# A change to a kernel

A Trainium2 kernel in raw Bass. Each change is traced through the code before it is run; then its result is given, and at the end why.

## The inputs

From the reference program:

~~~python
kernel_name = 'mk_macaron_d1_jaxref_r8_c07d61'
~~~

The reference program's inputs, by name, type and shape:

~~~text
L0_attn_resid: float32 [4, 1024, 128]
L0_attn_norm_w: float32 [128]
L0_attn_skip_w: float32 [256, 128]
L0_attn_in_w: float32 [256, 128]
L0_attn_conv_w: float32 [256, 4]
L0_attn_conv_b: float32 [256]
L0_attn_wd1: float32 [64, 256]
L0_attn_wd2: float32 [256, 64]
L0_attn_wd2_b: float32 [256]
L0_attn_wb: float32 [16, 256]
L0_attn_wc: float32 [16, 256]
L0_attn_A_log: float32 [256, 16]
L0_attn_W_D: float32 [256]
L0_attn_out_w: float32 [128, 256]
L0_ffn_centroids: float32 [8, 128]
L0_ffn_gamma: float32 [8, 128]
L0_ffn_beta: float32 [8, 128]
L0_ffn_W1: float32 [8, 512, 128]
L0_ffn_b1: float32 [8, 512]
L0_ffn_W2: float32 [8, 128, 512]
L0_ffn_b2: float32 [8, 128]
~~~

## The kernel

This version passes the check below. Parts that the changes do not touch are left out, as marked.

~~~python
from contextlib import ExitStack
import concourse.bass as bass
from concourse import mybir
ALU = mybir.AluOpType
ACT = mybir.ActivationFunctionType
F32 = mybir.dt.float32
BF16 = mybir.dt.bfloat16
I32 = mybir.dt.int32
AX = mybir.AxisListType.X
P = 128
D = 128
E = 8
F = 512
FC = F // P
TOK = 4096
NT = TOK // P
ST = NT + E - 1
WR = 3
XR = 12
YR = 12
AHEAD = 8
PK = F + FC * D + FC + 2 + D
O_W2, O_B1 = F, F + FC * D
O_G, O_B, O_B2 = O_B1 + FC, O_B1 + FC + 1, O_B1 + FC + 2
EPS = 1e-5
H2 = 2
NS = 16
R = 64
TAPS = 4
C = 512
CT = C // P
NCH = TOK // C
HIST = 4
LOOPS = (NCH - 4) // 2
U = 6
assert NT % 4 == 0 and XR % U == 0 and YR % U == 0
def lin(i, k, c):
    if isinstance(i, tuple):
        reg, a, b = i
        return reg * (a * k) + (b * k + c)
    return k * i + c
def wait(eng, sem, value):
    if not isinstance(value, int) or value > 0:
        eng.wait_ge(sem, value)
def at(i, size, off=0, n=None):
    n = size if n is None else n
    v = lin(i, size, off)
    return slice(v, v + n) if isinstance(v, int) else bass.ds(v, n)
def uses(r, ring):
    return -(-(ST - r) // ring)
def build(nc, a, out):
    with ExitStack() as ctx:
        def sb(name, shape, dt=F32):
            return ctx.enter_context(nc.sbuf_tensor(name, shape, dt))
        def ps(name, shape):
            return ctx.enter_context(nc.psum_tensor(name, shape, F32))
        def sem(name):
            return ctx.enter_context(nc.semaphore(name))
        X = sb("X", [P, NT, D])
        wall = sb("wall", [P, E, PK])
        centT = sb("centT", [D, E])
        DA, HB, HC = 4 * H2 * C, 4 * H2 * C, 4 * H2 * C
        XHN, WCN, YSN, XSN = NT * D, WR * PK, YR * D, XR * D
# ... lines 64 to 129 left out
        out_wT = sb("out_wT", [P, H2, D])
        xr = sb("xr", [P, CT, D])
        xrT = sb("xrT", [D, 2, HIST + C])
        cst = sb("cst", [P, CT, 6])
        cmom = sb("cmom", [P, 4, CT])
        csm = sb("csm", [P, 11, CT])
        xc = sb("xc", [P, 2, H2, C])
        sg = sb("sg", [P, 2, H2, C])
# ... lines 138 to 167 left out
        rows_d = nc.dram_tensor("normed_rows", [TOK, D], F32, kind="Internal").ap()
        res_d = nc.dram_tensor("results", [TOK + ST * P, D], F32, kind="Internal").ap()
# ... lines 170 to 188 left out
        s_sc = sem("scores_done")
        s_z = sem("alpha_arg_ready")
        s_ez = sem("alpha_exp_done")
        s_oh = sem("onehot_ready")
        s_rank = sem("ranks_done")
        s_place = sem("place_onehots_ready")
        s_inv = sem("slots_turned_round")
        s_idx = sem("indices_ready")
        s_xs = [sem(f"gathered{i}") for i in range(XR)]
        s_xt = sem("sorted_transposed")
        s_xsT = sem("sortedT_copied")
        s_wc = sem("weights_current")
        s_h = sem("hidden_done")
        s_ra = sem("relu_act_done")
        s_rd = sem("relu_dve_done")
        s_y = sem("result_done")
        s_ys = sem("result_copied")
        s_yst = [sem(f"scattered{i}") for i in range(YR)]
        s_g = [sem(f"results_loaded{i}") for i in range(NT // 4)]
        s_x1 = sem("ffn_residual_added")
        s_out = sem("output_stored")
        s_cln = sem("m_variances_ready")
        s_cl = sem("m_logs_ready")
        s_cr = sem("m_rstd_ready")
        s_nb = sem("m_scale_bias_ready")
        s_xr = sem("m_normed_ready")
        s_u0 = sem("m_transposed")
        s_xrT = sem("m_normedT_copied")
        s_hist = sem("m_history_copied")
        s_conv = sem("m_conv_done")
        s_skip = sem("m_skip_done")
        s_xc = sem("m_x_ready")
        s_sg = sem("m_gate_ready")
        s_rbc = sem("m_dtrank_bc_done")
        s_dtc = sem("m_dtrank_copied")
        s_hi = sem("m_bc_high_part")
        s_split = sem("m_bc_split")
        s_zz = sem("m_dtarg_done")
        s_abs = sem("m_dtarg_abs")
        s_ex = sem("m_softplus_exp")
        s_sp = sem("m_softplus_log")
        s_rz = sem("m_dtarg_relu")
        s_dt = sem("m_dt_ready")
        s_u = sem("m_dtx_ready")
        s_b = sem("m_b_broadcast")
        s_c = sem("m_c_broadcast")
        s_cs = sem("m_c_copied")
        s_dA = sem("m_decay_ready")
        s_bu = sem("m_dtxb_ready")
        s_scan = sem("m_scanned")
        s_car = sem("m_carry_saved")
        s_hc = sem("m_hc_ready")
        s_acc = sem("m_summed")
        s_yg = sem("m_y_read")
        s_gate = sem("m_gated")
        s_o = sem("m_projected")
        s_x2 = sem("m_residual_added")
        s_own2 = sem("m_norm_chain")
        s_own3 = sem("m_split_chain")
        block = ctx.enter_context(nc.Block())
        @block.sync
        def _(sp):
            for g in range(NT // 4):
                sp.dma_start(X[:, 4 * g:4 * g + 4, :], x_v[:, 4 * g:4 * g + 4, :]).then_inc(s_x[g], 16)
            sp.dma_start(centT[:, :], a["centT"]).then_inc(s_cent, 16)
            for dst, src in ((par, "par"), (in_wT, "in_wT"), (skip_wT, "skip_wT"), (wd2T, "wd2T")):
                sp.dma_start(dst[:, :], a[src]).then_inc(s_par, 16)
            for dst, src in ((wrbcT, "wrbcT"), (out_wT, "out_wT")):
                sp.dma_start(dst[:, :, :], a[src]).then_inc(s_par, 16)
            sp.dma_start(cw[:, :, :], a["conv_wT"].partition_broadcast(P)).then_inc(s_par, 16)
            for f in range(2):
                for g in range(NT // 4):
                    sp.wait_ge(s_xh, NT * f + 4 * (g + 1))
                    sp.dma_start(rows_v[:, 4 * g:4 * g + 4, :], xh[:, 4 * g:4 * g + 4, :]).then_inc(s_rows, 16)
                if f == 0:
                    sp.dma_start(wall[:, :, 0:O_B2], a["experts"]).then_inc(s_w, 16)
                    sp.dma_start(wall[:, :, O_B2:PK], a["b2"].partition_broadcast(P)).then_inc(s_w, 16)
                for r in range(YR):
                    sp.wait_ge(s_yst[r], 16 * uses(r, YR) * (f + 1))
                for g in range(NT // 4):
                    sp.dma_start(back[:, 4 * g:4 * g + 4, :], res_v[:, 4 * g:4 * g + 4, :]).then_inc(s_g[g], 16)
            for g in range(NT // 4):
                sp.wait_ge(s_x1, NT + 4 * (g + 1))
                sp.dma_start(out_v[:, 4 * g:4 * g + 4, :], X[:, 4 * g:4 * g + 4, :]).then_inc(s_out, 16)
            sp.wait_ge(s_out, 16 * NT // 4)
        @block.gpsimd
        def _(pool):
            pool.memset(ident[:, :], 0.0).then_inc(s_pc, 1)
            pool.memset(upper[:, :], 0.0).then_inc(s_pc, 1)
            pool.memset(ones_b[:, :], 1.0).then_inc(s_pc, 1)
            pool.memset(ones_f[:, :], 1.0).then_inc(s_pc, 1)
            pool.memset(xrT[:, 0, 0:HIST], 0.0).then_inc(s_pc, 1)
            pool.wait_ge(s_pc, 5)
            pool.affine_select(out=ident[:, :], in_=ident[:, :], compare_op=ALU.not_equal, fill=1.0,
                               base=0, pattern=[[-1, P]], channel_multiplier=1).then_inc(s_pc, 1)
            pool.affine_select(out=upper[:, :], in_=upper[:, :], compare_op=ALU.is_ge, fill=1.0,
                               base=0, pattern=[[-1, P]], channel_multiplier=1).then_inc(s_pc, 1)
            pool.iota(desc[:, :], pattern=[[-1, E]], base=E, channel_multiplier=0,
                      allow_small_or_imprecise_dtypes=True).then_inc(s_pc, 1)
            for con, n, step, base, mult in ((jcon, ST, 1, 0, 0), (placecon, P, 1, 0, 0), (tcon, NT, 1, 0, 0),
                                             (pcon, 1, 0, 1, 1), (sparecon, ST, P, TOK + 1, 1)):
                pool.iota(con[:, :], pattern=[[step, n]], base=base, channel_multiplier=mult,
                          allow_small_or_imprecise_dtypes=True).then_inc(s_pc, 1)
            def route(f):
                pool.wait_ge(s_rows, 16 * (NT // 4) * (f + 1))
                pool.wait_ge(s_idx, f + 1)
                def gather(j):
                    r = j % XR
                    wait(pool, s_xt, ST * f + j - XR + 1)
                    pool.indirect_dma_start(xs[:, r, :], None, rows_d,
                                            bass.IndirectOffsetOnAxis(ap=gidx[:, j:j + 1], axis=0)
                                            ).then_inc(s_xs[r], 16)
                def scatter(j):
                    r = j % YR
                    pool.wait_ge(s_ys, ST * f + j + 1)
                    pool.indirect_dma_start(res_d, bass.IndirectOffsetOnAxis(ap=sidx[:, j:j + 1], axis=0),
                                            ys[:, r, :], None).then_inc(s_yst[r], 16)
# ... lines 306 to 311 left out
            def dtx(p, par_):
                wait(pool, s_dt, lin(p, 2, 2))
                wait(pool, s_xc, lin(p, 2, 2))
                pool.tensor_tensor(u[:, par_], dt[:, par_], xc[:, par_], ALU.mult).then_inc(s_u, 1)
            def gate(o, par_):
                wait(pool, s_yg, lin(o, 2, 2))
                wait(pool, s_sg, lin(o, 2, 2))
                pool.tensor_tensor(yg[:, :, :], yg[:, :, :], sg[:, par_], ALU.mult).then_inc(s_gate, 1)
            def window(g, par_, post, prep):
                for n in range(NS):
                    wait(pool, s_scan, lin(g, 2 * NS, 2 * n + 2))
                    wait(pool, s_cs, lin(g, NS, n + 1))
                    wait(pool, s_acc, lin(g, 2 * NS, 2 * (n - 4) + 2))
                    pool.tensor_tensor(hc[:, n % 4], hb[:, n % 4],
                                       cs[:, n % 4].unsqueeze(1).broadcast_to([P, H2, C]),
                                       ALU.mult).then_inc(s_hc, 1)
                    if n == 3 and post is not None:
                        gate(post, 1 - par_)
                    if n == 13 and prep is not None:
                        dtx(prep, 1 - par_)
            route(0)
# ... lines 333 to 339 left out
            gate(NCH - 1, 1)
            route(1)
        @block.scalar
        def _(act):
            nc.scalar.preload_act_table_set("natural_log_exp_and_others")
            def ffn(f):
                act.wait_ge(s_lnin, f + 1)
                nc.scalar.activation(lnl[:, :, :], lnin[:, :, :], ACT.Ln).then_inc(s_lnl, 1)
                act.wait_ge(s_lnl, f + 1)
                nc.scalar.activation(rst[:, :, :], lnl[:, :, :], ACT.Exp, scale=-0.5).then_inc(s_rst, 1)
                for g in range(NT // 4):
                    act.wait_ge(s_trA, NT // 4 * f + g + 1)
                    if g >= 2:
                        act.wait_ge(s_sc, NT // 4 * f + g - 1)
                    nc.scalar.activation(ftT[:, g % 2], tr_ps[g % 2][:, :], ACT.Copy).then_inc(s_ftT, 1)
                if f == 0:
                    act.wait_ge(s_par, 16 * 7)
                    nc.scalar.activation(expA[:, :], alog, ACT.Exp).then_inc(s_ea, 1)
                act.wait_ge(s_z, f + 1)
                nc.scalar.activation(eal[:, :], zal[:, :], ACT.Exp, scale=-1.0).then_inc(s_ez, 1)
                def tile(j, s):
                    wait(act, s_xt, lin(j, 1, ST * f + 1))
                    wait(act, s_wc, lin(j, 1, ST * f + 1))
                    wait(act, s_h, lin(j, 1, ST * f - 2))
                    nc.scalar.activation(xsT[:, s % WR], xt_ps[s % 2], ACT.Identity,
                                         scale=wcur[:, s % WR, O_G:O_G + 1],
                                         bias=wcur[:, s % WR, O_B:O_B + 1]).then_inc(s_xsT, 1)
                def relu(j, s):
                    wait(act, s_h, lin(j, 1, ST * f + 1))
                    wait(act, s_y, lin(j, 1, ST * f - 2))
                    for c in (0, 1):
                        nc.scalar.activation(hT[:, s % WR, c], ha_ps[s % 2][:, P * c:P * c + P], ACT.Relu,
                                             bias=wcur[:, s % WR, O_B1 + c:O_B1 + c + 1]).then_inc(s_ra, 1)
                tile(0, 0)
                for j in range(U):
                    tile(j + 1, j + 1)
                    relu(j, j)
                with act.Fori(1, ST // U) as i:
                    for s in range(U):
                        tile((i, U, s + 1), s + 1)
                        relu((i, U, s), s)
                for j in range(ST // U * U, ST):
                    if j + 1 < ST:
                        tile(j + 1, j + 1)
                    relu(j, j)
            def prep_norm(p):
                wait(act, s_cln, lin(p, 1, 1))
                nc.scalar.activation(csm[:, 2:4, :], csm[:, 0:2, :], ACT.Ln).then_inc(s_cl, 1)
                wait(act, s_cl, lin(p, 1, 1))
                nc.scalar.activation(csm[:, 4:6, :], csm[:, 2:4, :], ACT.Exp, scale=-0.5).then_inc(s_cr, 1)
            def prep_xr(p):
                wait(act, s_nb, lin(p, 1, 1))
                wait(act, s_u0, lin(p, 1, 0))
                for k in range(CT):
                    ins = nc.scalar.activation(xr[:, k, :], X[:, at(p, CT, k, 1), :].rearrange("p o d -> p (o d)"),
                                               ACT.Identity, scale=csm[:, 7, k:k + 1], bias=csm[:, 10, k:k + 1])
                ins.then_inc(s_xr, 1)
            def prep_xrT(p, q):
                wait(act, s_u0, lin(p, 1, 1))
                nc.scalar.activation(xrT[:, q, HIST:HIST + C], w_ps[0][:, :], ACT.Copy).then_inc(s_xrT, 1)
                if q == 1:
                    nc.scalar.activation(xrT[:, 1, 0:HIST], xrT[:, 0, C:C + HIST], ACT.Copy).then_inc(s_hist, 1)
            def prep_silu(p, q):
                for h in range(H2):
                    wait(act, s_conv, lin(p, 2, h + 1))
                    wait(act, s_yg, lin(p, 2, -2))
                    nc.scalar.activation(xc[:, q, h], w_ps[1 - h][:, :], ACT.Silu,
                                         bias=conv_b[:, h:h + 1]).then_inc(s_xc, 1)
                for h in range(H2):
                    wait(act, s_skip, lin(p, 2, h + 1))
                    wait(act, s_gate, lin(p, 1, -1))
                    nc.scalar.activation(sg[:, q, h], w_ps[1 - h][:, :], ACT.Silu).then_inc(s_sg, 1)
                nc.scalar.preload_act_table_set("natural_log_exp_and_others")
            def prep_rbc(p, q):
                wait(act, s_rbc, lin(p, 1, 1))
                wait(act, s_zz, lin(p, 2, 0))
                nc.scalar.activation(bcs[64:128, q], w_ps[0][64:128, :], ACT.Copy).then_inc(s_hi, 1)
                nc.scalar.activation(dtr[:, :], w_ps[0][0:R, :], ACT.Copy).then_inc(s_dtc, 1)
            def prep_softplus(p):
                for h in range(H2):
                    wait(act, s_zz, lin(p, 2, h + 1))
                    wait(act, s_dt, lin(p, 2, h - 1))
                    nc.scalar.activation(sp_t[:, h], w_ps[h][:, :], ACT.Abs,
                                         bias=wd2_b[:, h:h + 1]).then_inc(s_abs, 1)
                for h in range(H2):
                    wait(act, s_abs, lin(p, 2, h + 1))
                    nc.scalar.activation(sp_t[:, h], sp_t[:, h], ACT.Exp, scale=-1.0).then_inc(s_ex, 1)
                for h in range(H2):
                    wait(act, s_ex, lin(p, 2, h + 1))
                    nc.scalar.activation(sp_t[:, h], sp_t[:, h], ACT.Ln, bias=1.0).then_inc(s_sp, 1)
            def decay(g, q, n):
                if n == 0:
                    wait(act, s_dt, lin(g, 2, 2))
                wait(act, s_scan, lin(g, 2 * NS, 2 * (n - 4) + 2))
                for h in range(H2):
                    nc.scalar.activation(dA[:, n % 4, h], dt[:, q, h], ACT.Exp,
                                         scale=negA[:, h * NS + n:h * NS + n + 1]).then_inc(s_dA, 1)
            def copy_c(g, n):
                wait(act, s_c, lin(g, NS, n + 1))
                wait(act, s_hc, lin(g, NS, n - 3))
                nc.scalar.activation(cs[:, n % 4], c_ps[n % 2][:, :], ACT.Copy).then_inc(s_cs, 1)
            def early(a, q, n):
                if n == 8:
                    prep_norm(a)
                if n == 10:
                    prep_xr(a)
                if n == 12:
                    prep_xrT(a, q)
            def late(b, q, n):
                if n == 4:
                    prep_silu(b, q)
                if n == 6:
                    prep_rbc(b, q)
                if n == 11:
                    prep_softplus(b)
            def window(g, q, a, b):
                for n in range(NS):
                    if n + 2 < NS:
                        decay(g, q, n + 2)
                    elif b is not None:
                        decay(b, 1 - q, n + 2 - NS)
                    if n + 1 < NS:
                        copy_c(g, n + 1)
                    elif b is not None:
                        copy_c(b, 0)
                    if b is not None:
                        late(b, 1 - q, n)
                    if a is not None:
                        early(a, q, n)
            ffn(0)
            act.wait_ge(s_dc, 11)
            for n in range(NS):
                early(0, 0, n)
            for n in range(NS):
                late(0, 0, n)
                early(1, 1, n)
            decay(0, 0, 0)
            decay(0, 0, 1)
            copy_c(0, 0)
            window(0, 0, 2, 1)
            with act.Fori(0, LOOPS) as i:
                window((i, 2, 1), 1, (i, 2, 3), (i, 2, 2))
                window((i, 2, 2), 0, (i, 2, 4), (i, 2, 3))
            for g in range(2 * LOOPS + 1, NCH):
                window(g, g % 2, g + 2 if g + 2 < NCH else None, g + 1 if g + 1 < NCH else None)
            ffn(1)
        @block.tensor
        def _(pe):
            mm = nc.tensor.matmul
            def ffn(f):
                pe.wait_ge(s_pc, 13)
                if f == 0:
                    pe.wait_ge(s_cent, 16)
                def scores(g):
                    pe.wait_ge(s_ftT, NT // 4 * f + g + 1)
                    for k in range(4):
                        last = mm(sc_ps[:, 4 * g + k, :], ftT[:, g % 2, P * k:P * k + P], centT[:, :],
                                  start=True, stop=True)
                    last.then_inc(s_sc, 1)
                for g in range(NT // 4):
                    pe.wait_ge(s_xh, NT * f + 4 * (g + 1))
                    if g >= 2:
                        pe.wait_ge(s_ftT, NT // 4 * f + g - 1)
                    for k in range(4):
                        last = nc.tensor.transpose(tr_ps[g % 2][:, P * k:P * k + P], xh[:, 4 * g + k, :], ident[:, :])
                    last.then_inc(s_trA, 1)
# ... lines 506 to 517 left out
                def transpose(j):
                    pe.wait_ge(s_xs[j % XR], 16 * (uses(j % XR, XR) * f + j // XR + 1))
                    wait(pe, s_xsT, ST * f + j - 1)
                    nc.tensor.transpose(xt_ps[j % 2], xs[:, j % XR, :], ident[:, :]).then_inc(s_xt, 1)
                def hidden(j):
                    pe.wait_ge(s_wc, ST * f + j + 1)
                    pe.wait_ge(s_xsT, ST * f + j + 1)
                    wait(pe, s_ra, 2 * (ST * f + j) - 2)
                    wait(pe, s_rd, 2 * (ST * f + j) - 2)
                    for c in range(FC):
                        to = (ha_ps if c < 2 else hd_ps)[j % 2]
                        last = mm(to[:, P * (c % 2):P * (c % 2) + P], wcur[:, j % WR, P * c:P * c + P],
                                  xsT[:, j % WR], start=True, stop=True)
                    last.then_inc(s_h, 1)
                def result(j):
                    pe.wait_ge(s_ra, 2 * (ST * f + j) + 2)
                    pe.wait_ge(s_rd, 2 * (ST * f + j) + 2)
                    wait(pe, s_ys, ST * f + j - 1)
                    for c in range(FC):
                        last = mm(y_ps[j % 2], hT[:, j % WR, c],
                                  wcur[:, j % WR, O_W2 + D * c:O_W2 + D * c + D],
                                  start=(c == 0), stop=(c == FC - 1))
                    last.then_inc(s_y, 1)
# ... lines 541 to 548 left out
            def p_transpose(p):
                wait(pe, s_xr, lin(p, 1, 1))
                wait(pe, s_rz, lin(p, 2, -1))
                wait(pe, s_abs, lin(p, 2, -1))
                for k in range(CT):
                    last = nc.tensor.transpose(w_ps[0][:, P * k:P * k + P], xr[:, k, :], ident[:, :])
                last.then_inc(s_u0, 1)
# ... lines 556 to 570 left out
            def p_skip(p, q, h):
                wait(pe, s_xc, lin(p, 2, h + 1))
                mm(w_ps[1 - h][:, :], skip_wT[:, P * h:P * h + P], xrT[:, q, HIST:HIST + C],
                   start=True, stop=True).then_inc(s_skip, 1)
            def p_rbc(p, q, h):
                if h == 0:
                    wait(pe, s_sg, lin(p, 2, 2))
                last = mm(w_ps[0][:, :], wrbcT[:, h], xc[:, q, h], start=(h == 0), stop=(h == 1))
                if h == 1:
                    last.then_inc(s_rbc, 1)
            def p_z(p, h):
                if h == 0:
                    wait(pe, s_dtc, lin(p, 1, 1))
                    wait(pe, s_split, lin(p, 1, 1))
                else:
                    wait(pe, s_x2, lin(p, 1, -1))
                mm(w_ps[h][:, :], wd2T[:, P * h:P * h + P], dtr[:, :], start=True, stop=True).then_inc(s_zz, 1)
            def bcast(g, q, n):
                if n == 0:
                    wait(pe, s_split, lin(g, 1, 1))
                wait(pe, s_bu, lin(g, NS, n - 1))
                mm(b_ps[n % 2][:, :], sel[:, n], bcs[:, q], start=True, stop=True).then_inc(s_b, 1)
                wait(pe, s_cs, lin(g, NS, n - 1))
                mm(c_ps[n % 2][:, :], sel[:, NS + n], bcs[:, q], start=True, stop=True).then_inc(s_c, 1)
            def summed(g, n):
                wait(pe, s_hc, lin(g, NS, n + 1))
                if n == 0:
                    wait(pe, s_yg, lin(g, 2, 0))
                for h in range(H2):
                    mm(acc_ps[h][:, :], ident[:, :], hc[:, n % 4, h], start=(n == 0), stop=(n == NS - 1),
                       ).then_inc(s_acc, 1)
            def project(o, tiles):
                if 0 in tiles:
                    wait(pe, s_gate, lin(o, 1, 1))
                for k in tiles:
                    for h in range(H2):
                        last = mm(w_ps[1][:, P * k:P * k + P], yg[:, h, P * k:P * k + P], out_wT[:, h],
                                  start=(h == 0), stop=(h == 1))
                if CT - 1 in tiles:
                    last.then_inc(s_o, 1)
            def early(a, q, n):
                if n == 12:
                    p_transpose(a)
                if n >= 12:
                    p_conv(a, q, 0, (n - 12,))
            def late(b, q, n):
                if n < 4:
                    p_conv(b, q, 1, (n,))
                if n == 4:
                    p_skip(b, q, 0)
                    p_skip(b, q, 1)
                if n in (5, 6):
                    p_rbc(b, q, n - 5)
                if n in (10, 11):
                    p_z(b, n - 10)
            def window(g, q, a, b, o):
                for n in range(NS):
                    if n + 1 < NS:
                        bcast(g, q, n + 1)
                    elif b is not None:
                        bcast(b, 1 - q, 0)
                    if b is not None:
                        late(b, 1 - q, n)
                    if n >= 2:
                        summed(g, n - 2)
                    elif o is not None:
                        summed(o, NS + n - 2)
                    if o is not None and n in (7, 8):
                        if b is None:
                            wait(pe, s_rz, lin(g, 2, 2))
                            wait(pe, s_abs, lin(g, 2, 2))
                        project(o, (0, 1) if n == 7 else (2, 3))
                    if a is not None:
                        early(a, q, n)
            ffn(0)
            pe.wait_ge(s_dc, 11)
            for n in range(NS):
                early(0, 0, n)
            for n in range(NS):
                late(0, 0, n)
                early(1, 1, n)
            bcast(0, 0, 0)
            window(0, 0, 2, 1, None)
            with pe.Fori(0, LOOPS) as i:
                window((i, 2, 1), 1, (i, 2, 3), (i, 2, 2), (i, 2, 0))
                window((i, 2, 2), 0, (i, 2, 4), (i, 2, 3), (i, 2, 1))
            for g in range(2 * LOOPS + 1, NCH):
                window(g, g % 2, g + 2 if g + 2 < NCH else None, g + 1 if g + 1 < NCH else None, g - 1)
            summed(NCH - 1, NS - 2)
            summed(NCH - 1, NS - 1)
            pe.wait_ge(s_x2, NCH - 1)
            project(NCH - 1, range(CT))
            ffn(1)
        @block.vector
        def _(dve):
            v = nc.vector
            chain = [0]
            def link(ins):
                chain[0] += 1
                ins.then_inc(own, 1)
                dve.wait_ge(own, chain[0])
            def bc(ap, axis, shape):
                return ap.unsqueeze(axis).broadcast_to(shape)
            v.memset(bcs[:, :, :], 0.0).then_inc(s_dc, 1)
            def consts():
                dve.wait_ge(s_pc, 13)
                link(v.tensor_reduce(rowsel[:, :], ident[:, :].rearrange("p (j n) -> p n j", j=4), AX, ALU.add))
                for k in range(4):
                    v.tensor_copy(sel[:, 8 * k:8 * k + 8, :],
                                  bc(rowsel[:, 8 * k:8 * k + 8], 2, [P, 8, P])).then_inc(s_dc, 1)
                dve.wait_ge(s_par, 16 * 7)
                dve.wait_ge(s_ea, 1)
                v.tensor_scalar(negA[:, :], expA[:, :], -1.0, None, ALU.mult).then_inc(s_dc, 1)
                link(v.tensor_scalar(in_wT[:, :], in_wT[:, :], norm_w, None, ALU.mult))
                v.tensor_scalar(skip_wT[:, :], skip_wT[:, :], norm_w, None, ALU.mult).then_inc(s_dc, 1)
                for k in range(TAPS):
                    v.tensor_tensor(cw[:, k], cw[:, k], in_wT[:, :], ALU.mult).then_inc(s_dc, 1)
            def moments(st, m):
                half = D // 2
                v.tensor_tensor(m[:, 0], st[:, :, 1], st[:, :, 4], ALU.add)
                v.tensor_tensor(m[:, 1], st[:, :, 1], st[:, :, 4], ALU.subtract)
                yield v.tensor_tensor(m[:, 2], st[:, :, 2], st[:, :, 5], ALU.add)
                v.tensor_scalar(m[:, 0], m[:, 0], 0.5, None, ALU.mult)
                v.tensor_scalar(m[:, 2], m[:, 2], 0.5 / half, None, ALU.mult)
                yield v.scalar_tensor_tensor(out=m[:, 1], in0=m[:, 1], scalar=0.25, in1=m[:, 1],
                                             op0=ALU.mult, op1=ALU.mult)
                yield v.tensor_tensor(m[:, 3], m[:, 1], m[:, 2], ALU.add)
            def ffn(f):
# ... lines 699 to 712 left out
                for t in range(NT):
                    v.tensor_scalar(xh[:, t, :], X[:, t, :], mean[:, t:t + 1], r12[:, t:t + 1],
                                    ALU.subtract, ALU.mult).then_inc(s_xh, 1)
                link(v.tensor_scalar(xa[:, :], rst[:, 0], 0.5, None, ALU.mult))
                link(v.tensor_tensor(xb[:, :], xa[:, :], mean, ALU.mult))
# ... lines 718 to 734 left out
                link(v.tensor_reduce(small[:, 0], tot[:, :].rearrange("p (e t) -> p e t", t=NT), AX, ALU.add))
                link(v.tensor_tensor(small[:, 1], ends, small[:, 0], ALU.subtract))
                link(v.tensor_tensor(tmpB[:, :], tmpA[:, :], tot[:, :], ALU.subtract))
                link(v.tensor_scalar(nti[:, 0], small[:, 0], float(P - 1), None, ALU.add))
                link(v.tensor_scalar(nti[:, 1], nti[:, 0], P.bit_length() - 1, None, ALU.logical_shift_right))
                link(v.tensor_copy(small[:, 2], nti[:, 1]))
                link(v.tensor_tensor_scan(out=small[:, 3], data0=ones_f[:, 0:E], data1=small[:, 2], initial=0.0,
                                          op0=ALU.mult, op1=ALU.add))
                link(v.tensor_tensor(small[:, 4], small[:, 3], small[:, 2], ALU.subtract))
                link(v.scalar_tensor_tensor(out=small[:, 5], in0=small[:, 4], scalar=float(P), in1=small[:, 1],
                                            op0=ALU.mult, op1=ALU.subtract))
                link(v.tensor_tensor(tmpB[:, :], tmpB[:, :], rank_ps, ALU.add))
                pos = tmpB[:, :].rearrange("p (e t) -> p e t", t=NT)
# ... lines 748 to 760 left out
                                    ALU.is_equal).then_inc(s_place, 1)
                link(v.tensor_tensor(cmp[:, :, :], bc(small[:, 3], 1, [P, ST, E]), bc(jcon[:, :], 2, [P, ST, E]),
                                     ALU.is_le))
                link(v.tensor_reduce(texf[:, :], cmp[:, :, :], AX, ALU.add))
                link(v.tensor_scalar(tex[:, :], texf[:, :], float(E - 1), None, ALU.min))
                dve.wait_ge(s_inv, f + 1)
                link(v.tensor_copy(inv_sb[:, 0:2, :].rearrange("p k j -> p (k j)"), inv_ps))
                link(v.scalar_tensor_tensor(out=inv_sb[:, 2], in0=inv_sb[:, 1], scalar=float(P), in1=inv_sb[:, 0],
                                            op0=ALU.mult, op1=ALU.add))
                link(v.tensor_scalar(inv_sb[:, 3], inv_sb[:, 2], 0.0, None, ALU.is_equal))
                link(v.tensor_tensor(inv_sb[:, 4], inv_sb[:, 3], sparecon[:, :], ALU.mult))
                link(v.scalar_tensor_tensor(out=sidx[:, :], in0=inv_sb[:, 2], scalar=-1.0, in1=inv_sb[:, 4],
                                            op0=ALU.add, op1=ALU.add))
                v.tensor_scalar(gidx[:, :], inv_sb[:, 2], -1.0, 0.0, ALU.add, ALU.max).then_inc(s_idx, 1)
                dve.wait_ge(s_ez, f + 1)
                link(v.tensor_scalar(eal[:, :], eal[:, :], 1.0, None, ALU.add))
                link(v.reciprocal(eal[:, :], eal[:, :]))
                link(v.tensor_scalar(half_alpha[:, :], eal[:, :], 0.5, None, ALU.mult))
                for t in range(NT):
                    last = v.tensor_scalar(X[:, t, :], X[:, t, :], xa[:, t:t + 1], xb[:, t:t + 1],
                                           ALU.mult, ALU.subtract)
                link(last)
                if f == 0:
                    consts()
                    dve.wait_ge(s_w, 32)
                def fetch(j, s):
                    e = dve.value_load(tex[0:1, at(j, 1)], min_val=0, max_val=E - 1)
                    wait(dve, s_y, lin(j, 1, ST * f - 2))
                    wait(dve, s_ys, lin(j, 1, ST * f - 2))
                    v.tensor_copy(wcur[:, s, :], wall[:, bass.ds(e, 1), :].rearrange("p o w -> p (o w)")
                                  ).then_inc(s_wc, 1)
                def relu(j, s):
                    wait(dve, s_h, lin(j, 1, ST * f + 1))
                    wait(dve, s_y, lin(j, 1, ST * f - 2))
                    for c in (2, 3):
                        v.tensor_scalar(hT[:, s, c], hd_ps[j % 2][:, P * (c - 2):P * (c - 2) + P],
                                        wcur[:, s, O_B1 + c:O_B1 + c + 1], 0.0,
                                        ALU.add, ALU.max).then_inc(s_rd, 1)
                def result(j):
                    dve.wait_ge(s_y, ST * f + j + 1)
                    r = j % YR
                    wait(dve, s_yst[r], 16 * (uses(r, YR) * f + j // YR))
                    v.tensor_tensor(ys[:, r, :], y_ps[j % 2], wcur[:, j % WR, O_B2:PK], ALU.add).then_inc(s_ys, 1)
                fetch(0, 0)
                fetch(1, 1)
                for j in range(ST):
                    relu(j, j % WR)
                    if j >= 1:
                        result(j - 1)
                    if j + 2 < ST:
                        fetch(j + 2, (j + 2) % WR)
                result(ST - 1)
                for t in range(NT):
                    if t % 4 == 0:
                        dve.wait_ge(s_g[t // 4], 16 * (f + 1))
                    v.scalar_tensor_tensor(out=X[:, t, :], in0=back[:, t, :], scalar=half_alpha[:, t:t + 1],
                                           in1=X[:, t, :], op0=ALU.mult, op1=ALU.add).then_inc(s_x1, 1)
            KN = 11
            own2 = s_own2
            def early(a, q, n):
                if n == 3:
                    for k in range(CT):
                        last = v.bn_stats(cst[:, k, :], X[:, at(a, CT, k, 1), :].rearrange("p o d -> p (o d)"))
                    step(last, a, 1)
                if n == 4:
                    for k, part in enumerate(moments(cst, cmom)):
                        step(part, a, 2 + k)
                if n == 5:
                    step(v.tensor_scalar(csm[:, 0], cmom[:, 3], EPS, None, ALU.add), a, 5)
                    step(v.reciprocal(csm[:, 6], csm[:, 0]), a, 6)
                if n == 6:
                    step(v.tensor_tensor(csm[:, 7], cmom[:, 3], csm[:, 6], ALU.mult), a, 7)
                    v.tensor_scalar(csm[:, 1], csm[:, 7], EPS, None, ALU.add).then_inc(s_cln, 1)
                if n == 9:
                    wait(dve, s_cr, lin(a, 1, 1))
                    step(v.tensor_tensor(csm[:, 7], csm[:, 4], csm[:, 5], ALU.mult), a, 8)
                    step(v.tensor_tensor(csm[:, 8], csm[:, 4], cmom[:, 0], ALU.mult), a, 9)
                    step(v.tensor_scalar(csm[:, 9], csm[:, 4], 1.0, None, ALU.add), a, 10)
                    v.scalar_tensor_tensor(out=csm[:, 10], in0=csm[:, 7], scalar=-1.0, in1=cmom[:, 0],
                                           op0=ALU.mult, op1=ALU.mult).then_inc(s_nb, 1)
                if n == 13:
                    wait(dve, s_xr, lin(a, 1, 1))
                    for k in range(CT):
                        xk = X[:, at(a, CT, k, 1), :].rearrange("p o d -> p (o d)")
                        ins = v.tensor_scalar(xk, xk, csm[:, 9, k:k + 1], csm[:, 8, k:k + 1],
                                              ALU.mult, ALU.subtract)
                    step(ins, a, 11)
            def late(b, q, n):
                if n in (7, 8, 9):
                    prep_split(b, q, n - 7)
                if n in (11, 12, 13):
                    prep_dt(b, q, n - 11)
            def step(ins, p, k):
                ins.then_inc(own2, 1)
                wait(dve, own2, lin(p, KN, k))
            def prep_split(p, q, k):
                mid = slice(96, 128)
                if k == 0:
                    wait(dve, s_hi, lin(p, 1, 1))
                    wait(dve, s_dtc, lin(p, 1, 1))
                    step3(v.tensor_tensor(bcr[mid, :], w_ps[0][mid, :], bcs[mid, q], ALU.subtract), p, 1)
                elif k == 1:
                    step3(v.tensor_copy(bcs[mid, q], bcr[mid, :]), p, 2)
                else:
                    v.tensor_tensor(bcs[0:32, q], bcr[mid, :], bcs[mid, q], ALU.subtract).then_inc(s_split, 1)
            def step3(ins, p, k):
                ins.then_inc(s_own3, 1)
                wait(dve, s_own3, lin(p, 2, k))
            def prep_dt(p, q, k):
                if k == 0:
                    for h in range(H2):
                        wait(dve, s_abs, lin(p, 2, h + 1))
                        v.tensor_scalar(dt[:, q, h], w_ps[h][:, :], wd2_b[:, h:h + 1], 0.0,
                                        ALU.add, ALU.max).then_inc(s_rz, 1)
                else:
                    h = k - 1
                    wait(dve, s_sp, lin(p, 2, h + 1))
                    wait(dve, s_rz, lin(p, 2, h + 1))
                    v.tensor_tensor(dt[:, q, h], dt[:, q, h], sp_t[:, h], ALU.add).then_inc(s_dt, 1)
            def dtxb(g, q, n):
                if n == 0:
                    wait(dve, s_u, lin(g, 1, 1))
                wait(dve, s_b, lin(g, NS, n + 1))
                wait(dve, s_scan, lin(g, 2 * NS, 2 * (n - 2) + 2))
                v.tensor_tensor(bu[:, n % 2], u[:, q], bc(b_ps[n % 2][:, :], 1, [P, H2, C]),
                                ALU.mult).then_inc(s_bu, 1)
            def save_carry(g, n):
                wait(dve, s_scan, lin(g, 2 * NS, 2 * n + 2))
                v.tensor_copy(carry[:, n, :], hb[:, n % 4, :, C - 1]).then_inc(s_car, 1)
            def scan(g, q, n):
                wait(dve, s_dA, lin(g, 2 * NS, 2 * n + 2))
                wait(dve, s_bu, lin(g, NS, n + 1))
                wait(dve, s_hc, lin(g, NS, n - 3))
                if q == 1:
                    if n == 0:
                        wait(dve, s_car, lin(g, NS // 2, NS // 2))
                for h in range(H2):
                    v.tensor_tensor_scan(out=hb[:, n % 4, h], data0=dA[:, n % 4, h], data1=bu[:, n % 2, h],
                                         initial=0.0 if q == 0 else carry[:, n, h:h + 1],
                                         op0=ALU.mult, op1=ALU.add).then_inc(s_scan, 1)
            def post_read(o, q):
                wait(dve, s_gate, lin(o, 1, 0))
                wait(dve, s_o, lin(o, 1, 0))
                wait(dve, s_acc, lin(o, 2 * NS, 2 * NS))
                for h in range(H2):
                    v.scalar_tensor_tensor(out=yg[:, h], in0=xc[:, q, h], scalar=w_D[:, h:h + 1],
                                           in1=acc_ps[h][:, :], op0=ALU.mult, op1=ALU.add).then_inc(s_yg, 1)
            def post_add(o):
                wait(dve, s_o, lin(o, 1, 1))
                xk = X[:, at(o, CT), :]
                v.tensor_tensor(xk, xk, w_ps[1][:, :].rearrange("p (t d) -> p t d", d=D), ALU.add).then_inc(s_x2, 1)
            def window(g, q, a, b, o):
                for n in range(NS):
                    if q == 0 and n >= 1:
                        save_carry(g, n - 1)
                    if n == 2 and o is not None:
                        post_read(o, 1 - q)
                    if n + 1 < NS:
                        dtxb(g, q, n + 1)
                    elif b is not None:
                        dtxb(b, 1 - q, 0)
                    scan(g, q, n)
                    if b is not None:
                        late(b, 1 - q, n)
                    if a is not None:
                        early(a, q, n)
                    if n == 9 and o is not None:
                        post_add(o)
                if q == 0:
                    save_carry(g, NS - 1)
            ffn(0)
            dve.wait_ge(s_x1, NT)
            for n in range(NS):
                early(0, 0, n)
            for n in range(NS):
                late(0, 0, n)
                early(1, 1, n)
            dtxb(0, 0, 0)
            window(0, 0, 2, 1, None)
            with dve.Fori(0, LOOPS) as i:
                window((i, 2, 1), 1, (i, 2, 3), (i, 2, 2), (i, 2, 0))
                window((i, 2, 2), 0, (i, 2, 4), (i, 2, 3), (i, 2, 1))
            for g in range(2 * LOOPS + 1, NCH):
                window(g, g % 2, g + 2 if g + 2 < NCH else None, g + 1 if g + 1 < NCH else None, g - 1)
            post_read(NCH - 1, 1)
            post_add(NCH - 1)
            dve.wait_ge(s_x2, NCH)
            ffn(1)
def kernel(**inputs):
    import numpy as np
    import concourse.bacc as bacc
    from concourse.bass_utils import run_bass_kernel_spmd as run
    i = {k: np.asarray(x) for k, x in inputs.items()}
    m = {k[len("L0_attn_"):]: x for k, x in i.items() if k.startswith("L0_attn_")}
    f = {k[len("L0_ffn_"):]: x for k, x in i.items() if k.startswith("L0_ffn_")}
    def halves(w):
        return w.reshape(2, 128, -1).transpose(1, 0, 2)
    arrays = {
        "x": m["resid"].reshape(4096, 128),
        "centT": f["centroids"].T,
        "experts": np.concatenate([
            f["W1"].transpose(2, 0, 1),
            f["W2"].reshape(8, 128, 4, 128).transpose(3, 0, 2, 1).reshape(128, 8, 512),
            f["b1"].reshape(8, 4, 128).transpose(2, 0, 1),
            f["gamma"].T[:, :, None], f["beta"].T[:, :, None]], axis=2),
        "b2": f["b2"],
        "par": np.concatenate([
# ... lines 968 to 979 left out
    aps = {k: nc.dram_tensor("in_" + k, x.shape, mybir.dt.float32, kind="ExternalInput").ap() for k, x in arrays.items()}
    out = nc.dram_tensor("out_y", (4096, 128), mybir.dt.float32, kind="ExternalOutput").ap()
# ... lines 982 to 985 left out
~~~

## The check

Each version is built for the chip and then run in the instruction-level simulator with its race detector on. The run must end, and the outputs must be finite and agree with the reference within bounds. A version can fail by a data race, a semaphore race, a deadlock, NaN or inf, wrong values, a read of memory that it has not written, or a refusal by the build. The simulator fills memory that was never written with NaN and refuses most reads of bytes that still belong to an earlier tile.

## Change 1, to the kernel above

~~~diff
--- before.py
+++ after.py
@@ -243,6 +243,7 @@
         s_gate = sem("m_gated")
         s_o = sem("m_projected")
         s_x2 = sem("m_residual_added")
+        s_res = sem("m_residual_scaled")
         s_own2 = sem("m_norm_chain")
         s_own3 = sem("m_split_chain")
         block = ctx.enter_context(nc.Block())
@@ -394,6 +395,11 @@
                     ins = nc.scalar.activation(xr[:, k, :], X[:, at(p, CT, k, 1), :].rearrange("p o d -> p (o d)"),
                                                ACT.Identity, scale=csm[:, 7, k:k + 1], bias=csm[:, 10, k:k + 1])
                 ins.then_inc(s_xr, 1)
+            def prep_res(p):
+                for k in range(CT):
+                    xk = X[:, at(p, CT, k, 1), :].rearrange("p o d -> p (o d)")
+                    ins = nc.scalar.activation(xk, xk, ACT.Identity, scale=csm[:, 9, k:k + 1], bias=csm[:, 8, k:k + 1])
+                ins.then_inc(s_res, 1)
             def prep_xrT(p, q):
                 wait(act, s_u0, lin(p, 1, 1))
                 nc.scalar.activation(xrT[:, q, HIST:HIST + C], w_ps[0][:, :], ACT.Copy).then_inc(s_xrT, 1)
@@ -445,6 +451,8 @@
                     prep_xr(a)
                 if n == 12:
                     prep_xrT(a, q)
+                if n == 13:
+                    prep_res(a)
             def late(b, q, n):
                 if n == 4:
                     prep_silu(b, q)
@@ -629,12 +637,12 @@
                         bcast(g, q, n + 1)
                     elif b is not None:
                         bcast(b, 1 - q, 0)
-                    if b is not None:
-                        late(b, 1 - q, n)
                     if n >= 2:
                         summed(g, n - 2)
                     elif o is not None:
                         summed(o, NS + n - 2)
+                    if b is not None:
+                        late(b, 1 - q, n)
                     if o is not None and n in (7, 8):
                         if b is None:
                             wait(pe, s_rz, lin(g, 2, 2))
@@ -815,7 +823,7 @@
                         dve.wait_ge(s_g[t // 4], 16 * (f + 1))
                     v.scalar_tensor_tensor(out=X[:, t, :], in0=back[:, t, :], scalar=half_alpha[:, t:t + 1],
                                            in1=X[:, t, :], op0=ALU.mult, op1=ALU.add).then_inc(s_x1, 1)
-            KN = 11
+            KN = 10
             own2 = s_own2
             def early(a, q, n):
                 if n == 3:
@@ -834,17 +842,12 @@
                 if n == 9:
                     wait(dve, s_cr, lin(a, 1, 1))
                     step(v.tensor_tensor(csm[:, 7], csm[:, 4], csm[:, 5], ALU.mult), a, 8)
-                    step(v.tensor_tensor(csm[:, 8], csm[:, 4], cmom[:, 0], ALU.mult), a, 9)
+                    wait(dve, s_res, lin(a, 1, 0))
+                    step(v.scalar_tensor_tensor(out=csm[:, 8], in0=csm[:, 4], scalar=-1.0, in1=cmom[:, 0],
+                                                op0=ALU.mult, op1=ALU.mult), a, 9)
                     step(v.tensor_scalar(csm[:, 9], csm[:, 4], 1.0, None, ALU.add), a, 10)
                     v.scalar_tensor_tensor(out=csm[:, 10], in0=csm[:, 7], scalar=-1.0, in1=cmom[:, 0],
                                            op0=ALU.mult, op1=ALU.mult).then_inc(s_nb, 1)
-                if n == 13:
-                    wait(dve, s_xr, lin(a, 1, 1))
-                    for k in range(CT):
-                        xk = X[:, at(a, CT, k, 1), :].rearrange("p o d -> p (o d)")
-                        ins = v.tensor_scalar(xk, xk, csm[:, 9, k:k + 1], csm[:, 8, k:k + 1],
-                                              ALU.mult, ALU.subtract)
-                    step(ins, a, 11)
             def late(b, q, n):
                 if n in (7, 8, 9):
                     prep_split(b, q, n - 7)
@@ -907,6 +910,7 @@
                                            in1=acc_ps[h][:, :], op0=ALU.mult, op1=ALU.add).then_inc(s_yg, 1)
             def post_add(o):
                 wait(dve, s_o, lin(o, 1, 1))
+                wait(dve, s_res, lin(o, 1, 1))
                 xk = X[:, at(o, CT), :]
                 v.tensor_tensor(xk, xk, w_ps[1][:, :].rearrange("p (t d) -> p t d", d=D), ALU.add).then_inc(s_x2, 1)
             def window(g, q, a, b, o):
~~~

### Trace

1. The hunks, in order.
- A new semaphore `s_res`.
- ACT `prep_res(p)`: four in-place activations on X chunk p, with scale `csm[:, 9]` and bias `csm[:, 8]`. The last one increments `s_res`.
- ACT `early` calls `prep_res(a)` at n == 13.
- PE `window`: `late` moves behind `summed`. It touches `acc_ps`, `w_ps` and their waits.
- DVE `KN` goes from 11 to 10.
- DVE `early` n == 9: a wait on `s_res`, and `csm[:, 8]` becomes the negated product. The n == 13 block goes, with its `s_xr` wait, its write of X and its step 11.
- DVE `post_add` waits for `s_res`.

2. Arithmetic of the residual. Before: X·`csm9` − `csm4`·`cmom0`. Now `csm8 = (csm4 * -1) * cmom0`, and ACTIVATE gives `func(scale * in + bias)`, so X·`csm9` + `csm8`. The values are equal. The operands are SBUF fp32 with [128,1] scale and bias, the form `prep_xr` has. Closed.

3. `KN`. The steps per p are: n = 3 gives 1; n = 4 gives three yields, 2 to 4; n = 5 gives 5 and 6; n = 6 gives 7; n = 9 gives 8, 9 and 10. That is ten increments, so p = 0 ends at 10 and p = 1 step 1 waits for 10 + 1 = 11. With the old eleventh gone, the count matches. `csm[:, 1]` and `csm[:, 10]` signal other semaphores. Closed.

4. RAW on `csm[:, 8]` and `csm[:, 9]` in `prep_res`. DVE waits for its own steps 9 and 10, then issues the write of `csm[:, 10]`, which increments `s_nb`. ACT waits `wait(act, s_nb, lin(p, 1, 1))` in `prep_xr` at n = 10, before n = 13. Closed. The WAR on these two columns, by the next chunk, is closed by `wait(dve, s_res, lin(a, 1, 0))`: for a = 1 it needs `s_res` >= 1, so `prep_res(0)` is complete.

5. X itself. `prep_xr(p)` reads chunk p on ACT and `prep_res(p)` overwrites it. Between them `prep_xrT` waits `s_u0` >= p + 1, and PE raises that only after `wait(pe, s_xr, lin(p, 1, 1))`. So the reads are complete. DVE's `bn_stats` reads of the chunk precede `s_nb` through step 1. `post_add` now waits `s_res` >= o + 1 before its read and write. Closed.

6. What else did the removed `wait(dve, s_xr, lin(a, 1, 1))` hold? `prep_xr(a)` reads four columns of `csm[:, 7]` as scale and of `csm[:, 10]` as bias. The next chunk's DVE `early` writes `csm[:, 7]` twice: at n == 6, `step(v.tensor_tensor(csm[:, 7], cmom[:, 3], csm[:, 6], ALU.mult), a, 7)`, and at n == 9 as step 8. The n == 9 writes come after `s_cr` >= a + 1. For a = 1 that is ACT's `prep_norm(1)`, issued after `prep_xrT(0)`, whose `s_u0` wait implies that `prep_xr(0)` is complete. So the n == 9 writes of columns 7 and 10 are ordered. The n == 6 write needs another chain.

7. A steady trip of the n == 6 write, window g with a = g + 2. It must follow `prep_xr(g + 1)`, which ACT runs in window g − 1 at n = 10. DVE has passed `scan(g, q, 0)`, which waits `s_dA` >= 32g + 2. Those are the increments of `decay(g, ., 0)`, issued by ACT in window g − 1 at n = 14, after `prep_xrT(g + 1)` at n = 12 had waited on `s_u0`. So `s_xr` leads to PE, to `s_u0`, to ACT, to `s_dA`, to DVE. Ordered. For window 0 with a = 2, `decay(0, 0, 0)` follows the whole prologue on ACT, so it is ordered too.

8. The prologue, a = 1. DVE runs `for n in range(NS): early(0, 0, n)`, then per n `late(0, 0, n)` and `early(1, 1, n)`. Its sequence after chunk 0's `s_cr` >= 1 is:
- steps 8, 9 and 10 (the `s_res` wait has value 0 and is skipped by `wait`);
- the write of `csm[:, 10]`, incrementing `s_nb` to 1;
- n = 10 to 15 of `early(0)`: now nothing;
- second loop, n = 0 to 2: `late` does nothing before n = 7;
- n = 3: `bn_stats` on chunk 1, own step 11; n = 4: steps 12 to 14; n = 5: `csm[:, 0]` and `csm[:, 6]`, steps 15 and 16;
- n = 6: write of `csm[:, 7]`.
The only waits in that stretch are on `own2`, which DVE raises itself.

9. The other side. ACT is released by `s_nb` >= 1; `wait(act, s_u0, 0)` is skipped. It then issues four activations that read `csm[:, 7, k:k+1]`, the last raising `s_xr` to 1. Is there any path from `s_xr` = 1 to DVE before n = 6? Its printed consumer is PE `p_transpose(0)`, which raises `s_u0` for ACT. DVE's first waits on others after n = 6 are `s_hi` and `s_dtc` in `prep_split` at n = 7. None comes earlier. `s_cr` >= 1 was met before `prep_xr(0)` began. So ACT's read of `csm[:, 7]` for chunk 0 and DVE's write of it for chunk 1 have no order. The Trainium skill's architecture page says that engines run in parallel and synchronize only through semaphores. DVE's several small operations and its four `bn_stats` may usually take longer than the four activations, but that is time, not order.

10. In the same stretch, `csm[:, 0]` and `csm[:, 1]` are safe: ACT's `Ln` of them completes before its `Exp`, which raises the `s_cr` that DVE has waited on. `cmom` and `cst` are used by DVE alone, and `csm[:, 6]` likewise.

11. PE reordering, by trips. At n = 4, `summed(g, 2)` waits `s_hc` for tile 2, which needs `scan(g, 2)` and `copy_c(g, 2)`; neither needs `p_skip(b)` of the same trip, and `bcast(5)` is issued before both. At n = 1, `summed(o, 15)` feeds `post_read` at DVE n = 2 as before. At n = 10, `summed(g, 8)` needs `copy_c(8)` from ACT n = 7, after `prep_rbc` at n = 6, which needs `p_rbc` at PE n = 6: already issued. No cycle appears in the printed lines. The waits inside `p_conv` are left out and stay unjudged.

12. New waits and deadlock. `s_res` >= a at DVE n = 9 needs `prep_res(a − 1)` from the preceding window or prologue loop, and `post_add(o)` needs an earlier chunk still. Neither closes a cycle.

13. Weighing. The arithmetic, the counts, X and the PE move hold up. Removing the `s_xr` wait leaves the chunk 1 write of `csm[:, 7]` at n == 6 unordered against `prep_xr(0)` on every schedule, and it is met in the prologue. Stale or altered scale values would follow only if the timing really overlapped. The forecast is a data race on `csm[:, 7]` between ScalarE and VectorE.

Verdict before the run: it fails with a data race (chance of passing: 5 in 100).

### Result

The version failed with a data race.

~~~text
RaceCondition: Single-core race (core 0)
WRITE(csm) without proper synchronization with prior op READ(csm) which is Activation instruction #132, but this WRITE is only synchronized with Activation instructions through #131.
Prior Instruction I-1548 : ACT Activation wait:S[m_scale_bias_ready]>=1 out=[dt.float32@xr_set:[[512, 128], [1, 128]]] in=[dt.float32@X_set:[[4096, 128], [1, 128]], dt.float32@csm_set+40:[[44, 128], [1, 1]], dt.float32@csm_set+28:[[44, 128], [1, 1]], 0] func=ActivationFunctionType.Identity 
Current Instruction I-6858 : DVE TensorTensor wait:S[m_norm_chain]>=16 out=[dt.float32@csm_set+28:[[44, 128], [1, 4]]] in=[dt.float32@cmom_set+12:[[16, 128], [1, 4]], dt.float32@csm_set+24:[[44, 128], [1, 4]]] op=AluOpType.mult  update:S[m_norm_chain]++1
~~~

## Trying a fix

Step 9 found this fault: the READ, Activation #132, is `prep_xr(0)` with k = 0, and `csm_set+28` is `csm[:, 7]`. The DVE write with `S[m_norm_chain]>=16` is chunk 1's at n == 6. It needs a wait for the preceding chunk's `s_xr`.

~~~diff
--- before.py
+++ after.py
@@ -838,4 +838,5 @@
                     step(v.reciprocal(csm[:, 6], csm[:, 0]), a, 6)
                 if n == 6:
+                    wait(dve, s_xr, lin(a, 1, 0))
                     step(v.tensor_tensor(csm[:, 7], cmom[:, 3], csm[:, 6], ALU.mult), a, 7)
                     v.tensor_scalar(csm[:, 1], csm[:, 7], EPS, None, ALU.add).then_inc(s_cln, 1)
~~~

For a = 1 the new wait needs `s_xr` >= 1, so all four reads in `prep_xr(0)` precede the write; for a = 0 it is skipped. ACT reaches that increment from an earlier `s_nb`, so no cycle forms. `KN` is unaffected, and the next `s_xr` increment follows DVE's later `s_nb`. The moved PE order shows no cycle in the printed lines. The lines of `p_conv` that are left out carry the remaining risk. Chance of passing: 92 in 100.

The patched version passed the check.

The pass confirms that the added `s_xr` wait orders the reported pair and closes no cycle in this check; the patched version was not run on a chip. It cures the fault and keeps the whole change. It gives up only the overlap of chunk 1's step 7 with `prep_xr(0)`; in steady trips that order already held. The n == 9 writes need no mend, since `s_cr` covers them.

## Why change 1 failed

In the passing kernel, DVE's `wait(dve, s_xr, lin(a, 1, 1))` protected these reads; change 1 deleted it with the residual block. By the Trainium skill's architecture page, unsynchronized access to the same memory is a real hazard. A chip is exposed too: nothing but timing keeps ACT from reading chunk 1's intermediate product as chunk 0's scale. Whether it would misread is not run.

The trace in hindsight. The forecast reached the real cause; steps 8 and 9 decided it. The patched version keeps the negated `csm[:, 8]`, `KN = 10`, the `s_res` waits and the PE order, so its pass supports steps 2, 3, 11 and 12 for this check. Step 11 left the waits inside the omitted `p_conv` unjudged, and the pass shows no fault there. The remark in step 9 on which engine may usually be slower is a guess on timing; the finding did not rest on it.

To carry over. When a block moves to another engine, list every buffer that its deleted wait protected, here the `csm[:, 7]` still read by `prep_xr`, and check that another chain of waits orders each next rewrite of it, in the steady loop and in the prologue. Here the prologue lacks the `s_dA` wait that orders the n == 6 write in the steady loop.
